# A change to a kernel

A Trainium2 kernel in raw Bass. Each change is traced through the code before it is run; then its result is given, and at the end why.

## The inputs

From the reference program:

~~~python
kernel_name = 'mk_adaln_d1_jaxref_r8_82b8c5'
_drawn_inputs = setup_inputs
def setup_inputs(seed: int=0):
    np.random.seed(seed)
    _w = jnp.asarray
    def _L0_attn_setup():
        import jax, jax.numpy as jnp
        import numpy as np
        NUM_HEADS = 16
        HEAD_DIM = 64
        NEG_INF = -1000000000.0
        def rotary_embedding(x, seq_len, head_dim):
            positions = jnp.arange(seq_len)
            dim_pairs = jnp.arange(0, head_dim, 2)
            freqs = 1.0 / 10000.0 ** (dim_pairs / head_dim)
            angles = positions[:, None] * freqs[None, :]
            cos = jnp.cos(angles)[:, None, :]
            sin = jnp.sin(angles)[:, None, :]
            x1 = x[..., ::2]
            x2 = x[..., 1::2]
            out1 = x1 * cos - x2 * sin
            out2 = x1 * sin + x2 * cos
            return jnp.stack([out1, out2], axis=-1).reshape(x.shape)
        key = jax.random.key(seed)
        k1, k2, k3 = jax.random.split(key, 3)
        batch, seq_len, embed_dim = (2, 256, 128)
        x = jax.random.normal(k1, (batch, seq_len, embed_dim), dtype=jnp.float32)
        W_qkv = jax.random.normal(k2, (embed_dim, 3 * NUM_HEADS * HEAD_DIM), dtype=jnp.float32) * 0.02
        W_out = jax.random.normal(k3, (NUM_HEADS * HEAD_DIM, embed_dim), dtype=jnp.float32) * 0.02
        return {'x': x, 'W_qkv': W_qkv, 'W_out': W_out}
    _L0_attn_in = _L0_attn_setup()
    def _L0_ffn_setup():
        import jax, jax.numpy as jnp
        import numpy as np
        B, S, H, E, K, I = (4, 256, 128, 8, 2, 512)
        GATE_EPS = 1e-06
        LN_EPS = 1e-05
        key = jax.random.key(seed)
        k0, k1, k2, k3 = jax.random.split(key, 4)
        x = jax.random.normal(k0, (B, S, H), jnp.float32)
        gate_w = jax.random.normal(k1, (E, H), jnp.float32) * np.float32(np.sqrt(2.0 / (H + E)))
        expert_bias = jnp.zeros((E,), jnp.float32)
        w_up = jax.random.normal(k2, (E, I, H), jnp.float32) * np.float32(np.sqrt(2.0 / (H + I)))
        w_down = jax.random.normal(k3, (E, H, I), jnp.float32) * np.float32(np.sqrt(2.0 / (H + I)))
        return {'x': x, 'gate_w': gate_w, 'expert_bias': expert_bias, 'w_up': w_up, 'w_down': w_down}
    _L0_ffn_in = _L0_ffn_setup()
    _L0_c = _w((lambda *s: np.random.randn(*s).astype(np.float32) * 0.05)(8, 128))
    _L0_wmod = _w((lambda *s: np.random.randn(*s).astype(np.float32) * 0.05)(128, 6 * 128) * 128 ** (-0.5))
    _d = {'L0_attn_x': _L0_attn_in['x'], 'L0_attn_W_qkv': _L0_attn_in['W_qkv'], 'L0_attn_W_out': _L0_attn_in['W_out'], 'L0_ffn_gate_w': _L0_ffn_in['gate_w'], 'L0_ffn_expert_bias': _L0_ffn_in['expert_bias'], 'L0_ffn_w_up': _L0_ffn_in['w_up'], 'L0_ffn_w_down': _L0_ffn_in['w_down'], 'L0_c': _L0_c, 'L0_wmod': _L0_wmod}
    _x0 = _d['L0_attn_x']
    _d['L0_attn_x'] = jax.random.normal(jax.random.fold_in(jax.random.key(seed), 1), (8, 512, 128), dtype=_x0.dtype)
    del _x0
    return _d
def setup_inputs(seed=0):
    import zlib
    import numpy as np
    out = dict(_drawn_inputs(seed))
    spreads = {'L0_ffn_expert_bias': (0.0, 0.1)}
    factors = {'L0_attn_W_qkv': 5.764, 'L0_attn_W_out': 6.161}
    for name, (base, spread) in spreads.items():
        noise = np.random.default_rng([zlib.crc32(name.encode()), seed]).standard_normal(out[name].shape)
        drawn = base * np.exp(spread * noise) if base else spread * noise
        out[name] = jnp.asarray(drawn.astype(out[name].dtype))
    for name, factor in factors.items():
        out[name] = (out[name] * factor).astype(out[name].dtype)
    return out
~~~

## The kernel

This version passes the check below. Parts that the changes do not touch are left out, as marked.

~~~python
from contextlib import ExitStack
import concourse.bass as bass
from concourse import mybir
F32 = mybir.dt.float32
F32R = mybir.dt.float32r
BF16 = mybir.dt.bfloat16
ACT = mybir.ActivationFunctionType
ALU = mybir.AluOpType
AX = mybir.AxisListType
P = 128
B, S, E = 8, 512, 128
NT = B * S // P
TB = S // P
NH, HD = 16, 64
HP = NH // 2
STEPS = B * HP
NX, I = 8, 512
IC = I // P
NQ = NT // 4
GROUPS = ((0, NQ), (NQ, NT))
WH = NX * I // 2
GATE_EPS, LN_EPS = 1e-6, 1e-5
# ... lines 23 to 25 left out
def wait(engine, semaphore, value):
    if not isinstance(value, int) or value > 0:
        engine.wait_ge(semaphore, value)
def in_pairs(engine, count, body):
    body(0, 0)
    body(1, 1)
    with engine.Fori(1, count // 2) as i:
        body(2 * i, 0)
        body(2 * i + 1, 1)
def adaln_kernel(nc, x_in, w_qkv, w_out, gate_w, expert_bias, w_up, w_down, c_t, w_mod,
                 cos_in, sin_in, ident_in, mask_in, rank_in, out):
    ctx = ExitStack()
    with ctx:
        def sem(name):
            return ctx.enter_context(nc.semaphore(name))
        def sb(scope, name, shape, dt=F32):
            return scope.enter_context(nc.sbuf_tensor(name, shape, dt))
        ps = ctx.enter_context(nc.psum_tensor("ps", [P, 8, 512], F32))
        x_all = sb(ctx, "x_all", [P, NT, E])
        h_hi = sb(ctx, "h_hi", [P, NT * P], F32R)
        h_lo = sb(ctx, "h_lo", [P, NT * P], F32R)
        rows4 = sb(ctx, "rows4", [B, 4, E])
        ident = sb(ctx, "ident", [P, P])
# ... lines 49 to 56 stand in the diff
            sem(n) for n in ("d_x0", "d_x1", "d_x2", "d_x3", "d_late", "d_e0", "d_e1", "d_e2", "d_e3"))
        d_x, d_e = (d_x0, d_x1, d_x2, d_x3), (d_e0, d_e1, d_e2, d_e3)
        def chain(engine, done, base=0):
            count = [base]
            def step(*instructions):
                for ins in instructions:
                    ins.then_inc(done, 1)
                    count[0] = count[0] + 1
                wait(engine, done, count[0])
            return step
        NORM_STEPS = 14
        HALF, OVER_E, EPS, MINUS_HALF, ONE_AND_HALF = range(5)
        NUMBERS = (0.5, 1.0 / E, LN_EPS, -0.5, 1.5)
        def norm_factors(step, e, st, mean_, rstd_, t):
            t0, t1, t2 = t
            def k(i):
                return numbers[:, i, 0:t0.shape[-1]]
            step(e.tensor_tensor(t0, st(1), st(4), op=ALU.subtract),
                 e.tensor_tensor(t1, st(1), st(4), op=ALU.add),
                 e.tensor_tensor(t2, st(2), st(5), op=ALU.add))
            step(e.tensor_tensor(t0, t0, k(HALF), op=ALU.mult),
                 e.tensor_tensor(mean_, t1, k(HALF), op=ALU.mult),
                 e.tensor_tensor(t2, t2, k(OVER_E), op=ALU.mult))
            step(e.tensor_tensor(t0, t0, t0, op=ALU.mult),
                 e.tensor_tensor(t2, t2, k(EPS), op=ALU.add))
            step(e.tensor_tensor(t1, t0, t2, op=ALU.add))
            step(e.tensor_tensor(t2, t1, k(MINUS_HALF), op=ALU.pow))
            step(e.tensor_tensor(t0, t2, t2, op=ALU.mult))
            step(e.tensor_tensor(t0, t0, t1, op=ALU.mult))
# ... lines 86 to 98 stand in the diff
                                      mean[:, bass.ds(b * TB + t, 1)], rstd[:, bass.ds(b * TB + t, 1)],
                                      ALU.subtract, ALU.mult)
            return ins
        att = ctx.enter_context(ExitStack())
        wq_hi = sb(att, "wq_hi", [P, HP * 384], F32R)
        wq_lo = sb(att, "wq_lo", [P, HP * 384], F32R)
        wo = sb(att, "wo", [P, HP * E])
        ga = sb(att, "ga", [P, B, E])
        cos = sb(att, "cos", [P, TB, 256])
        sin = sb(att, "sin", [P, TB, 256])
        ident_b = sb(att, "ident_b", [P, P], BF16)
        mask_b = sb(att, "mask_b", [P, P], BF16)
        with ExitStack() as ph:
            wq_f = sb(ph, "wq_f", [P, HP * 384])
            mask_f = sb(ph, "mask_f", [P, P])
            ct = sb(ph, "ct", [P, 3, B])
            wm = sb(ph, "wm", [P, 6 * E])
            mod1 = sb(ph, "mod1", [P, 2, B])
# ... lines 117 to 126 stand in the diff
                @block.sync
                def _(e):
                    e.dma_start(ct[:, 0, :], c_t).then_inc(d_c, 16)
                    xv = x_in.rearrange("(n p) f -> p n f", p=P)
                    for q in range(4):
                        e.dma_start(x_all[:, NQ * q:NQ * (q + 1), :], xv[:, NQ * q:NQ * (q + 1), :])\
                            .then_inc(d_x[q], 16)
                    e.dma_start(cos[:].rearrange("p t f -> p (t f)"), cos_in).then_inc(d_late, 16)
                    e.dma_start(sin[:].rearrange("p t f -> p (t f)"), sin_in).then_inc(d_late, 16)
                    e.dma_start(wo[:].rearrange("p (h f) -> p h f", h=HP),
                                w_out.rearrange("(h p) f -> p h f", p=P)).then_inc(d_late, 16)
                @block.scalar
                def _(e):
                    e.dma_start(wm[:], w_mod).then_inc(d_m, 16)
                    e.dma_start(ident[:], ident_in).then_inc(d_i, 16)
                    e.dma_start(wq_f[:], w_qkv).then_inc(d_w, 16)
# ... lines 143 to 150 stand in the diff
                    wait(e, s_mod, 2)
                    def batch(b, par):
                        shift, scale = (mod1[:, i, bass.ds(b, 1)] for i in range(2))
                        wait(e, s_tr, b + 1)
                        wait(e, s_lo, b - 1)
                        wait(e, s_pause, b)
                        e.copy(pause[:, 1:2], pause[:, 0:1]).then_inc(s_pause, 1)
                        e.activation(ht[:, par, :], ps[:, par, :], ACT.Identity, bias=shift,
                                     scale=scale).then_inc(s_ht, 1)
                    in_pairs(e, B, batch)
                @block.tensor
                def _(e):
                    wait(e, s_silu, 1)
                    wait(e, d_m, 16)
                    for i in range(2):
                        e.matmul(ps[:, 3, i * B:(i + 1) * B], wm[:, i * E:(i + 1) * E], ct[:, 1, :], start=True,
                                 stop=True).then_inc(s_mm, 1)
                    e.matmul(ps[0:B, 2, :], ct[:, 1, :], wm[:, 2 * E:], start=True, stop=True).then_inc(s_mm, 1)
                    wait(e, d_i, 16)
                    wait(e, s_rows, 1)
                    for b in range(B):
                        mm = e.matmul(ps[:, 4 + b // TB, b % TB * E:(b % TB + 1) * E],
                                      ident[0:B, b:b + 1].to_broadcast([B, P]), rows4[:, 0, :], start=True, stop=True)
                    mm.then_inc(s_gb, 1)
                    def batch(b, par):
                        wait(e, s_xh, b + 1)
                        wait(e, s_ht, b - 1)
                        for t in range(TB):
                            mm = e.transpose(ps[:, par, t * P:(t + 1) * P], xh[:, par, t, :], ident[:])
                        mm.then_inc(s_tr, 1)
                    in_pairs(e, B, batch)
                @block.vector
                def _(e):
                    step = chain(e, s_dve)
                    wait(e, s_exp, 1)
                    step(e.tensor_scalar(ct[:, 1, :], ct[:, 1, :], 1.0, None, ALU.add))
                    step(e.reciprocal(ct[:, 2, :], ct[:, 1, :]))
                    e.tensor_tensor(ct[:, 1, :], ct[:, 0, :], ct[:, 2, :], op=ALU.mult).then_inc(s_silu, 1)
                    def tile_stats(first, last):
                        for n in range(first, last):
                            if n % NQ == 0:
                                wait(e, d_x[n // NQ], 16)
                            e.bn_stats(stats[:, n, :], x_all[:, n, :]).then_inc(s_st, 1)
                    tile_stats(0, NT // 2)
                    wait(e, s_mm, 3)
                    e.tensor_copy(mod1[:, 0, :], ps[:, 3, 0:B]).then_inc(s_mod, 1)
                    e.tensor_scalar(mod1[:, 1, :], ps[:, 3, B:2 * B], 1.0, None, ALU.add).then_inc(s_mod, 1)
                    step(e.tensor_copy(rows4[:].rearrange("b k f -> b (k f)"), ps[0:B, 2, :]))
                    step(e.tensor_scalar(rows4[:, 2, :], rows4[:, 2, :], 1.0, None, ALU.add))
                    for m in (0, 3):
                        src = rows4[:, m, :]
                        step(e.tensor_scalar(gt[:, 0], src, 0.0, 2.0, ALU.is_ge, ALU.mult),
                             e.scalar_tensor_tensor(out=gt[:, 1], in0=src, scalar=-1.0, in1=src,
                                                    op0=ALU.mult, op1=ALU.max))
                        step(e.tensor_scalar(gt[:, 0], gt[:, 0], -1.0, None, ALU.add))
                        ins = e.scalar_tensor_tensor(out=src, in0=gt[:, 1], scalar=0.25, in1=gt[:, 0],
                                                     op0=ALU.max, op1=ALU.mult)
                        if m == 0:
# ... lines 209 to 215 stand in the diff
                        wait(e, s_hi, b + 1)
# ... lines 217 to 228 stand in the diff
                    step(e.tensor_copy(ident_b[:], ident[:]), e.tensor_copy(mask_b[:], mask_f[:]))
                @block.gpsimd
                def _(e):
                    for i, number in enumerate(NUMBERS):
# ... lines 233 to 240 stand in the diff
            hb = [[sb(ph, f"hb{p}{q}", [P, S], F32R) for q in "hl"] for p in range(2)]
            raw = [sb(ph, f"raw{p}", [P, TB, 384]) for p in range(2)]
            rot = sb(ph, "rot", [P, TB, 256])
            qk = sb(ph, "qk", [P, TB, 256])
            qt = [[sb(ph, f"qt{p}{q}", [P, S], F32R) for q in "hl"] for p in range(2)]
            kt = [[sb(ph, f"kt{p}{q}", [P, S], F32R) for q in "hl"] for p in range(2)]
            prob = sb(ph, "prob", [P, 4, S])
            probt = [sb(ph, f"probt{p}", [P, 2, TB, S]) for p in range(2)]
            nmax = sb(ph, "nmax", [P, 2, NU])
            den = sb(ph, "den", [P, 2, NU])
            rden = sb(ph, "rden", [P, NU])
            rrep = sb(ph, "rrep", [P, TB, 2, HD])
            ones = sb(ph, "ones", [P, NU])
            wog = sb(ph, "wog", [P, E])
            ot = sb(ph, "ot", [P, S])
            s_hb = [sem("b_hb0"), sem("b_hb1")]
            (p_prj, p_tr, p_s, p_pt, p_o, p_r, p_out, a_raw, a_hi, a_exp, a_pt, a_r,
             v_max, v_pt, v_cos, v_lo, v_rden, v_ot, v_acc, g_sin, g_rot, g_rep, g_one, g_wo) = (
                sem("b_" + n) for n in (
                    "prj", "tr", "s", "pt", "o", "r", "out", "araw", "ahi", "aexp", "apt",
# ... lines 261 to 269 left out
            def work_bank(k):
                return ps[:, k % 2, :]
            def pe_project(e, n, par, t):
# ... lines 273 to 281 left out
                hi, lo = (hb[nxt][q][:, t * P:(t + 1) * P] for q in range(2))
                e.matmul(o, hi, wq_hi[:, cols], start=True, stop=False)
                e.matmul(o, hi, wq_lo[:, cols], start=False, stop=False)
                e.matmul(o, lo, wq_hi[:, cols], start=False, stop=True).then_inc(p_prj, 1)
            def pe_turn(e, n, which):
# ... lines 287 to 289 left out
                for t in range(TB):
                    mm = e.transpose(work_bank(which)[:, t * P:(t + 1) * P],
                                     qk[:, t, which * P:(which + 1) * P], ident[:])
                mm.then_inc(p_tr, 1)
            def pe_scores(e, n, par, u):
# ... lines 295 to 300 left out
                o = ps[:, bank_s + u % 2, 0:w]
                rows = slice(j * HD, (j + 1) * HD)
                cols = slice(i * P, (i + 1) * P)
                e.matmul(o, qt[par][0][rows, cols], kt[par][0][rows, 0:w], start=True, stop=False)
                e.matmul(o, qt[par][1][rows, cols], kt[par][0][rows, 0:w], start=False, stop=False)
                e.matmul(o, qt[par][0][rows, cols], kt[par][1][rows, 0:w], start=False, stop=False)
                e.matmul(ps[:, bank_s + u % 2, w - P:w], ident_b[:], mask_b[:], start=False,
                         stop=True).then_inc(p_s, 1)
            def pe_turn_prob(e, n, u):
                wait(e, a_exp, NU * n + u + 1)
                wait(e, *(stored(n, u - 2) if u >= 2 else stored(n - 1, NU + u - 2)))
                for kk in range(UNITS[u][1] + 1):
                    mm = e.transpose(ps[:, bank_pt + u % 2, kk * P:(kk + 1) * P],
                                     prob[:, u % 4, kk * P:(kk + 1) * P], ident[:])
                mm.then_inc(p_pt, 1)
            def pe_values(e, n, par):
# ... lines 317 to 319 left out
                for kk in range(TB):
                    for j in range(2):
                        mm = e.matmul(ps[j * HD:(j + 1) * HD, bank_o, kk * P:S],
                                      raw[par][:, kk, 256 + j * HD:256 + (j + 1) * HD],
                                      probt[par][:, j, kk, kk * P:S], start=(kk == 0), stop=(kk == TB - 1))
                mm.then_inc(p_o, 1)
            def pe_turn_sum(e, n):
                wait(e, g_rep, n + 1)
                wait(e, v_acc, n)
                for i in range(TB):
                    mm = e.transpose(ps[:, bank_r, i * P:(i + 1) * P],
                                     rrep[:, i, :, :].rearrange("p j f -> p (j f)"), ident[:])
                mm.then_inc(p_r, 1)
            def pe_out(e, n):
                wait(e, g_wo, n + 1)
                wait(e, v_ot, n + 1)
                for t in range(TB):
                    mm = e.matmul(ps[:, bank_r, t * P:(t + 1) * P], ot[:, t * P:(t + 1) * P],
                                  wog[:], start=True, stop=True)
                mm.then_inc(p_out, 1)
# ... lines 340 to 344 left out
            PE_ORDER = [("scores", 0, NOW), ("scores", 1, NOW), ("turn_prob'", 7, BEFORE), ("project", 0, AFTER),
# ... lines 346 to 348 left out
                        ("scores", 5, NOW), ("turn", 0, AFTER), ("turn", 1, AFTER), ("turn_prob", 4, NOW),
                        ("scores", 6, NOW), ("turn_prob", 5, NOW), ("scores", 7, NOW), ("out", 0, BEFORE),
                        ("turn_prob", 6, NOW)]
            PE_PARTS = {
# ... lines 353 to 359 left out
                "turn": lambda e, n, par, which: pe_turn(e, n, which)}
            def act_raw(e, n, par, t):
# ... lines 362 to 365 left out
                e.copy(raw[1 - par][:, t, :], work_bank(t)[:, 0:384]).then_inc(a_raw, 1)
            def act_hi(e, n, par, which):
# ... lines 368 to 371 left out
                e.copy(dst[:], work_bank(which)).then_inc(a_hi, 1)
            def act_exp(e, n, par, u):
# ... lines 374 to 379 left out
                e.activation(prob[:, u % 4, 0:width(u)], ps[:, bank_s + u % 2, 0:width(u)], ACT.Exp,
                             bias=nmax[:, par, u:u + 1],
                             accum_out=den[:, par, 2 * i + j:2 * i + j + 1]).then_inc(a_exp, 1)
            def store_prob(e, n, par, u, copy):
# ... lines 384 to 387 left out
                copy(probt[par][:, j, 0:i + 1, i * P:(i + 1) * P],
                     ps[:, bank_pt + u % 2, 0:width(u)].rearrange("p (k q) -> p k q", q=P))\
                    .then_inc(stored(0, u)[0], 1)
            def act_r(e, n):
                wait(e, p_r, n + 1)
                wait(e, p_out, n)
                e.copy(ot[:], ps[:, bank_r, :]).then_inc(a_r, 1)
            ACT_ORDER = [("exp", 0, NOW), ("store'", 7, BEFORE), ("exp", 1, NOW), ("raw", 0, AFTER),
                         ("raw", 1, AFTER), ("store", 0, NOW), ("exp", 2, NOW), ("raw", 2, AFTER), ("exp", 3, NOW),
                         ("raw", 3, AFTER), ("sum", 0, BEFORE), ("exp", 4, NOW), ("store", 3, NOW), ("exp", 5, NOW),
                         ("hi", 0, AFTER), ("hi", 1, AFTER), ("store", 4, NOW), ("exp", 6, NOW), ("exp", 7, NOW)]
            ACT_PARTS = {
                "store'": lambda e, n, par, u: store_prob(e, n - 1, 1 - par, u, e.copy),
                "store": lambda e, n, par, u: store_prob(e, n, par, u, e.copy),
                "exp": act_exp,
                "raw": act_raw,
                "sum": lambda e, n, par, _: act_r(e, n - 1),
                "hi": act_hi}
            def dve_max(e, n, par, u):
                wait(e, p_s, NU * n + u + 1)
                e.tensor_reduce(nmax[:, par, u:u + 1], ps[:, bank_s + u % 2, 0:width(u)], AX.X, ALU.max,
                                negate=True).then_inc(v_max, 1)
            def dve_cos(e, n, par, half):
# ... lines 411 to 414 left out
                e.tensor_tensor(qk[:, t, :], raw[1 - par][:, t, 0:256], cos[:, t, :], op=ALU.mult).then_inc(v_cos, 1)
            def dve_lo(e, n, par, which):
                wait(e, a_hi, 2 * (n + 1) + which + 1)
                hi, lo = (qt, kt)[which][1 - par]
                e.tensor_tensor(lo[:], work_bank(which), hi[:], op=ALU.subtract).then_inc(v_lo, 1)
            def dve_rden(e, n, par):
                wait(e, a_exp, NU * (n + 1))
                wait(e, g_rep, n)
                e.reciprocal(rden[:], den[:, par, :]).then_inc(v_rden, 1)
            def dve_ot(e, n):
                wait(e, a_r, n + 1)
                wait(e, p_o, n + 1)
                e.tensor_tensor(ot[:], ps[:, bank_o, :], ot[:], op=ALU.mult).then_inc(v_ot, 1)
            def dve_acc(e, n):
                wait(e, p_out, n + 1)
                wait(e, v_acc, n)
                dst = x_all[:, bass.ds((n // HP) * TB, TB), :]
                e.tensor_tensor(dst, ps[:, bank_r, :].rearrange("p (t f) -> p t f", t=TB), dst,
                                op=ALU.add).then_inc(v_acc, 1)
# ... lines 434 to 446 left out
            def pool_rep(e, n):
                wait(e, v_rden, n + 1)
                wait(e, p_r, n)
                e.tensor_tensor(rrep[:].rearrange("p t j f -> p (t j) f"),
                                rden[:].unsqueeze(2).to_broadcast([P, NU, HD]),
                                ones[:].unsqueeze(2).to_broadcast([P, NU, HD]), op=ALU.mult).then_inc(g_rep, 1)
            def pool_rotate(e, n, par, half):
# ... lines 454 to 459 left out
                for k in range(2):
                    e.tensor_tensor(part(rot, k), part(raw[1 - par], 1 - k), part(sin, k), op=ALU.mult)\
# ... lines 462 to 464 left out
                e.tensor_tensor(qk[:, t, :], qk[:, t, :], rot[:, t, :], op=ALU.add).then_inc(g_rot, 1)
            def pool_wo(e, n):
                wait(e, p_out, n)
                e.tensor_tensor(wog[:], wo[:, bass.ds((n % HP) * E, E)],
                                ga[:, bass.ds(n // HP, 1), :].rearrange("p a f -> p (a f)"),
                                op=ALU.mult).then_inc(g_wo, 1)
# ... lines 471 to 475 left out
            def all_steps(e, table, parts):
# ... lines 477 to 480 left out
                with e.Fori(1, (STEPS - 2) // 2) as i:
# ... lines 482 to 485 left out
            with nc.Block() as block:
                @block.sync
                def _(e):
                    def load(m, par):
                        cols = bass.ds(e.snap((m // HP) * S) if not isinstance(m, int) else (m // HP) * S, S)
                        wait(e, p_prj, 4 * (m - 1))
                        for q, src in enumerate((h_hi, h_lo)):
# ... lines 493 to 499 left out
                    with e.Fori(1, STEPS // 2) as i:
# ... lines 501 to 519 left out
        ffn = ctx.enter_context(ExitStack())
        mod = sb(ffn, "mod", [P, B, 3, E])
        logits = sb(ffn, "logits", [P, NT, NX])
        share = sb(ffn, "share", [P, NT, NX])
        expo = sb(ffn, "expo", [P, NT, NX])
        r8 = sb(ffn, "r8", [P, 2, NT, NX])
        r1 = sb(ffn, "r1", [P, 4, NT])
        best, place, total, under = (r1[:, i, :] for i in range(4))
        rank = sb(ffn, "rank", [P, NX])
        w3_hi, w3_lo = sem("w3_hi"), sem("w3_lo")
        def over(a):
            return a.unsqueeze(2).to_broadcast([P, NT, NX])
        def part(q):
            cols = slice(q % 2 * WH, (q % 2 + 1) * WH)
            return w_raw[:, q % 3, :], (wu, wd)[q // 2][0][:, cols], (wu, wd)[q // 2][1][:, cols]
        wu = [sb(ffn, f"wu{q}", [P, NX * I], F32R) for q in "hl"]
        wd = [sb(ffn, f"wd{q}", [P, NX * IC * E], F32R) for q in "hl"]
        with ExitStack() as ph:
            gate_sb = sb(ph, "gate_sb", [P, NX])
            bias_sb = sb(ph, "bias_sb", [P, NX])
# ... lines 540 to 550 stand in the diff
                e.tensor_tensor(lo, raw_, hi, op=ALU.subtract).then_inc(s_wlo, 1)
            with nc.Block() as block:
                @block.sync
                def _(e):
                    e.dma_start(gate_sb[:], gate_w).then_inc(d_k, 16)
                    e.dma_start(rank[:], rank_in).then_inc(d_k, 16)
                    e.dma_start(bias_sb[:], expert_bias.partition_broadcast(P)).then_inc(d_k, 16)
                    wait(e, s_wlo, 1)
# ... lines 559 to 566 stand in the diff
                def _(e):
                    def high(q):
                        raw_, hi, lo = part(q)
                        wait(e, d_e[q], 16)
# ... lines 571 to 577 stand in the diff
                        wait(e, s_tr, b + 1)
                        wait(e, s_lo, b - 1)
                        wait(e, s_lg, b - 1)
                        wait(e, s_pause, b)
                        e.copy(pause[:, 1:2], pause[:, 0:1]).then_inc(s_pause, 1)
                        e.activation(ht[:, par, :], ps[:, par, :], ACT.Identity, bias=shift,
# ... lines 584 to 598 stand in the diff
                @block.tensor
                def _(e):
# ... lines 601 to 630 stand in the diff
                        e.tensor_copy(h_hi[:, bass.ds(b * S, S)], ht[:, par, :]).then_inc(s_hi, 1)
                        wait(e, s_hi, b + 1)
                        e.tensor_tensor(h_lo[:, bass.ds(b * S, S)], ht[:, par, :], h_hi[:, bass.ds(b * S, S)],
                                        op=ALU.subtract).then_inc(s_lo, 1)
                        wait(e, s_lg, b + 1)
                        e.tensor_tensor(logits[:, bass.ds(b * TB, TB), :],
                                        ps[:, 2 + par, 0:TB * NX].rearrange("p (t x) -> p t x", x=NX),
# ... lines 638 to 649 stand in the diff
                    wait(e, s_lgs, B + 1)
                    e.tensor_tensor(r8[:, 0], logits[:], over(best), op=ALU.subtract).then_inc(s_top, 1)
        with ExitStack() as ph:
            NC = NX * IC
            hf = sb(ph, "hf", [P, 4, S])
            hh = sb(ph, "hh", [P, 4, S], F32R)
            hl = sb(ph, "hl", [P, 4, S], F32R)
            st4 = sb(ph, "st4", [P, TB, 6])
            m4 = sb(ph, "m4", [P, TB])
            r4 = sb(ph, "r4", [P, TB])
            t4 = sb(ph, "t4", [P, 3, TB])
            acc = sb(ph, "acc", [P, NT, E])
            h2 = sb(ph, "h2", [P, TB, E])
            y4 = sb(ph, "y4", [P, TB, E])
            yt = sb(ph, "yt", [P, 2, S])
            (p_up, p_dn, p_ty, a_y, a_ge, a_hi, v_hi, v_lo, v_acc, v_st, v_y, v_xh, g_nf, g_f, g_h, g_y, d_out) = (
                sem("d_" + n) for n in ("up", "dn", "ty", "ay", "ge", "ahi", "hi", "lo", "acc", "st", "y", "vxh", "gnf", "gf", "gh", "gy", "out"))
            s_rt, g_lo = sem("d_rt"), sem("d_glo")
# ... lines 668 to 673 left out
            def router(e):
                rk = rank[:].unsqueeze(1).to_broadcast([P, NT, NX])
                first, t = r8[:, 0], r8[:, 1]
                step = chain(e, s_rt)
                step(e.tensor_reduce(total, expo[:], AX.X, ALU.add),
                     e.scalar_tensor_tensor(out=t, in0=expo[:], scalar=1.0, in1=rk, op0=ALU.is_equal, op1=ALU.mult))
                step(e.tensor_reduce(place, t, AX.X, ALU.max))
                step(e.tensor_tensor(first, rk, over(place), op=ALU.is_equal))
                step(e.scalar_tensor_tensor(out=expo[:], in0=first, scalar=-2.0, in1=expo[:], op0=ALU.mult, op1=ALU.add))
                step(e.tensor_reduce(best, expo[:], AX.X, ALU.max))
                step(e.tensor_tensor(t, expo[:], over(best), op=ALU.is_equal),
                     e.scalar_tensor_tensor(out=under, in0=total, scalar=GATE_EPS, in1=best, op0=ALU.mult, op1=ALU.add))
                step(e.tensor_tensor(t, t, rk, op=ALU.mult),
                     e.tensor_scalar(under, under, 1.0, None, ALU.add))
                step(e.tensor_reduce(place, t, AX.X, ALU.max),
                     e.reciprocal(total, under))
                step(e.tensor_tensor(t, rk, over(place), op=ALU.is_equal))
                step(e.tensor_tensor(t, t, over(best), op=ALU.mult))
                step(e.tensor_tensor(t, t, first, op=ALU.add))
                step(e.tensor_tensor(share[:], t, over(total), op=ALU.mult))
            bank_y, bank_t = 4, 6
            def up(e, n, k):
                g = NC * n + k
                wait(e, a_ge, g - 3)
                o = ps[:, k % 4, :]
# ... lines 699 to 703 left out
            def down(e, n, k):
# ... lines 705 to 712 left out
                w = slice(k * E, (k + 1) * E)
                o = ps[:, bank_y + x % 2, :]
# ... lines 715 to 717 left out
            def turn_y(e, n, x):
                wait(e, a_y, NX * n + x + 1)
                wait(e, v_acc, NX * n + x - 1)
                for t in range(TB):
                    mm = e.transpose(ps[:, bank_t + x % 2, t * P:(t + 1) * P], yt[:, x % 2, t * P:(t + 1) * P],
                                     ident[:])
                mm.then_inc(p_ty, 1)
# ... lines 725 to 741 left out
            def store_y(e, n, x):
                wait(e, p_dn, NC * n + IC * (x + 1))
                wait(e, p_ty, NX * n + x - 1)
                e.copy(yt[:, x % 2, :], ps[:, bank_y + x % 2, :]).then_inc(a_y, 1)
            def act4(e, n, now=True, before=True):
                for k in range(NC):
                    if now:
# ... lines 749 to 753 left out
                        e.activation(hf[:, k % 4, :], ps[:, k % 4, :], ACT.Gelu).then_inc(a_ge, 1)
                        if isinstance(n, int) and n == 0 and k == BY_POOL - 1:
                            wait(e, d_e[3], 16)
                            e.copy(part(3)[1], part(3)[0]).then_inc(w3_hi, 1)
                        if k % 2 or (isinstance(n, int) and n == 0 and k < BY_POOL):
                            wait(e, a_ge, g + 1)
                            wait(e, p_dn, g - 3)
                            e.copy(hh[:, k % 4, :], hf[:, k % 4, :]).then_inc(a_hi, 1)
                    each(k, LAG + 1, now, before, n, lambda m, x: store_y(e, m, x))
            def add_up(e, n, x):
                wait(e, p_ty, NX * n + x + 1)
                wait(e, v_acc, NX * n + x)
                for t in range(TB):
                    dst = acc[:, bass.ds(n * TB + t, 1), :].rearrange("p a f -> p (a f)")
                    src = ps[:, bank_t + x % 2, t * P:(t + 1) * P]
                    wt = share[:, bass.ds(n * TB + t, 1), x:x + 1].rearrange("p a f -> p (a f)")
                    if x == 0:
                        ins = e.tensor_scalar(dst, src, wt, None, ALU.mult)
                    else:
                        ins = e.scalar_tensor_tensor(out=dst, in0=src, scalar=wt, in1=dst, op0=ALU.mult, op1=ALU.add)
                ins.then_inc(v_acc, 1)
            def dve4(e, n, now=True, before=True):
                for k in range(NC):
                    if now and k == 0 and isinstance(n, int) and n == 0:
                        router(e)
                    if now and not (isinstance(n, int) and n == 0 and k < BY_POOL):
# ... lines 780 to 788 left out
                        e.tensor_tensor(hl[:, k % 4, :], hf[:, k % 4, :], hh[:, k % 4, :],
                                        op=ALU.subtract).then_inc(v_lo, 1)
# ... lines 791 to 795 left out
                    if before and k == 6:
# ... lines 797 to 799 left out
                        for t in range(TB):
                            e.bn_stats(st4[:, t, :], acc[:, bass.ds(m * TB + t, 1), :].rearrange("p a f -> p (a f)"))\
                                .then_inc(v_st, 1)
                    if before and k == 13:
# ... lines 804 to 806 left out
                        for t in range(TB):
                            ts = e.tensor_scalar(y4[:, t, :], acc[:, bass.ds(m * TB + t, 1), :].rearrange("p a f -> p (a f)"),
                                                 m4[:, t:t + 1], r4[:, t:t + 1], ALU.subtract, ALU.mult)
                        ts.then_inc(v_y, 1)
            def pool4(e, m):
                rows = bass.ds(m * TB, TB)
                def over(k):
                    return mod[:, bass.ds(m, 1), k:k + 1, :].rearrange("p a c f -> p (a c) f")\
                        .to_broadcast([P, TB, E])
                step = chain(e, g_h, 2 * m)
                wait(e, v_xh, m + 1)
                step(e.tensor_tensor(h2[:], h2[:], over(1), op=ALU.mult))
                step(e.tensor_tensor(h2[:], h2[:], over(0), op=ALU.add))
                wait(e, v_st, TB * (m + 1))
                wait(e, v_y, m)
                norm_factors(chain(e, g_f, NORM_STEPS * m), e, lambda k: st4[:, :, k], m4[:], r4[:],
                             [t4[:, i, :] for i in range(3)]).then_inc(g_nf, 1)
                wait(e, v_y, m + 1)
                step = chain(e, g_y, 3 * m)
                step(e.tensor_tensor(y4[:], y4[:], h2[:], op=ALU.add))
                step(e.tensor_tensor(y4[:], y4[:], over(2), op=ALU.mult))
                step(e.tensor_tensor(x_all[:, rows, :], x_all[:, rows, :], y4[:], op=ALU.add))
# ... lines 829 to 834 left out
            with nc.Block() as block:
# ... lines 836 to 845 left out
                def _(e):
                    for k in range(BY_POOL):
                        wait(e, a_hi, k + 1)
                        wait(e, p_dn, k - 3)
                        e.tensor_tensor(hl[:, k % 4, :], hf[:, k % 4, :], hh[:, k % 4, :],
                                        op=ALU.subtract).then_inc(g_lo, 1)
                    wait(e, w3_hi, 1)
                    e.tensor_tensor(part(3)[2], part(3)[0], part(3)[1], op=ALU.subtract).then_inc(w3_lo, 1)
# ... lines 854 to 857 left out
                def _(e):
                    ov = out.rearrange("(n p) f -> p n f", p=P)
                    with e.Fori(0, B) as m:
                        wait(e, g_y, 3 * m + 3)
                        e.dma_start(ov[:, bass.ds(m * TB, TB), :], x_all[:, bass.ds(m * TB, TB), :]).then_inc(d_out, 16)
                    wait(e, d_out, 16 * B)
# ... lines 864 to 903 left out
~~~

## The check

Each version is built for the chip and then run in the instruction-level simulator with its race detector on. The run must end, and the outputs must be finite and agree with the reference within bounds. A version can fail by a data race, a semaphore race, a deadlock, NaN or inf, wrong values, a read of memory that it has not written, or a refusal by the build. The simulator fills memory that was never written with NaN and refuses most reads of bytes that still belong to an earlier tile. The race detector takes semaphore waits and drains, with what follows from them, as order. Queue order serves between TensorE's matmuls and transposes, except in the row-tile case below; on another engine it does not order a compute instruction's write after an earlier compute instruction's read, whatever the distance. It also counts as data races, when nothing orders them, two engines on one PSUM bank and 32-partition quadrant, reads included; two matmuls from different row tiles of one tiling mode into one bank and quadrant; and two Pool instructions in which different Q7 cores both read or both write the same 16 partitions, the cores being counted from each operand's start partition. A wait on an engine's compute instruction covers its earlier compute instructions. Most reads of SBUF or PSUM bytes last written under another tensor's name are refused, padding included.

## Change 1, to the kernel above

~~~diff
--- before.py
+++ after.py
@@ -49,8 +49,8 @@
         stats = sb(ctx, "stats", [P, NT, 6])
         mean = sb(ctx, "mean", [P, NT])
         rstd = sb(ctx, "rstd", [P, NT])
-        tmp = sb(ctx, "tmp", [P, 3, NT - NQ])
-        numbers = sb(ctx, "numbers", [P, 5, NT - NQ])
+        tmp = sb(ctx, "tmp", [P, 4, NT])
+        numbers = sb(ctx, "numbers", [P, 5, TB])
         pause = sb(ctx, "pause", [P, 2])
         w_raw = sb(ctx, "w_raw", [P, 3, WH])
         (d_x0, d_x1, d_x2, d_x3, d_late, d_e0, d_e1, d_e2, d_e3) = (
@@ -86,13 +86,39 @@
             step(e.tensor_tensor(t0, t0, k(MINUS_HALF), op=ALU.mult))
             step(e.tensor_tensor(t0, t0, k(ONE_AND_HALF), op=ALU.add))
             return e.tensor_tensor(rstd_, t2, t0, op=ALU.mult)
-        def group_factors(e, g, ready, done, finished):
+        def factors_begin(step, e, st, mean_, t):
+            t0, t1, t2 = t
+            step(e.tensor_tensor(t0, st(1), st(4), op=ALU.subtract),
+                 e.tensor_tensor(t1, st(1), st(4), op=ALU.add),
+                 e.tensor_tensor(t2, st(2), st(5), op=ALU.add))
+            step(e.tensor_scalar(mean_, t1, 0.5, None, ALU.mult),
+                 e.tensor_tensor(t0, t0, t0, op=ALU.mult),
+                 e.tensor_scalar(t2, t2, 1.0 / E, LN_EPS, ALU.mult, ALU.add))
+            return e.scalar_tensor_tensor(out=t1, in0=t0, scalar=0.25, in1=t2, op0=ALU.mult, op1=ALU.add)
+        def factors_end(step, e, rstd_, root, t):
+            t0, t1, t2 = t
+            step(e.reciprocal(t2, root))
+            step(e.tensor_tensor(t0, t2, t2, op=ALU.mult))
+            step(e.tensor_tensor(t0, t0, t1, op=ALU.mult))
+            step(e.tensor_scalar(t0, t0, -0.5, 1.5, ALU.mult, ALU.add))
+            return e.tensor_tensor(rstd_, t2, t0, op=ALU.mult)
+        def group(g):
             first, last = GROUPS[g]
             rows = slice(first, last)
-            wait(e, ready, last)
-            wait(e, finished, first // TB)
-            norm_factors(chain(e, done, NORM_STEPS * g), e, lambda k: stats[:, rows, k], mean[:, rows], rstd[:, rows],
-                         [tmp[:, i, 0:last - first] for i in range(3)]).then_inc(finished, (last - first) // TB)
+            return (lambda k: stats[:, rows, k]), mean[:, rows], rstd[:, rows], \
+                [tmp[:, i, rows] for i in range(3)], tmp[:, 3, rows], last
+        def group_begin(e, step, g, s_st, s_var):
+            st, mean_, rstd_, t, root, last = group(g)
+            wait(e, s_st, last)
+            factors_begin(step, e, st, mean_, t).then_inc(s_var, 1)
+        def group_end(e, step, g, s_root):
+            st, mean_, rstd_, t, root, last = group(g)
+            wait(e, s_root, g + 1)
+            step(factors_end(step, e, rstd_, root, t))
+        def group_root(e, g, s_var, s_root):
+            st, mean_, rstd_, t, root, last = group(g)
+            wait(e, s_var, g + 1)
+            e.activation(root, t[1], ACT.Sqrt).then_inc(s_root, 1)
         def normalise(e, b, out_):
             for t in range(TB):
                 ins = e.tensor_scalar(out_[:, t, :], x_all[:, bass.ds(b * TB + t, 1), :].rearrange("p a f -> p (a f)"),
@@ -117,10 +143,10 @@
             gt = sb(ph, "gt", [B, 2, E])
             xh = sb(ph, "xh1", [P, 2, TB, E])
             ht = sb(ph, "ht1", [P, 2, S])
-            (d_c, d_m, d_w, d_i, d_k, s_exp, s_silu, s_mm, s_mod, s_rows, s_ga, s_st, s_dve, s_pool, s_nf, s_xh,
+            (d_c, d_m, d_w, d_i, d_k, s_exp, s_silu, s_mm, s_mod, s_rows, s_ga, s_st, s_dve, s_var, s_root, s_xh,
              s_tr, s_hi, s_ht, s_lo, s_whi, s_wlo, s_gb, s_num, s_pause) = (
                 sem("a_" + n) for n in (
-                    "dc", "dm", "dw", "di", "dk", "exp", "silu", "mm", "mod", "rows", "ga", "st", "dve", "pool", "nf",
+                    "dc", "dm", "dw", "di", "dk", "exp", "silu", "mm", "mod", "rows", "ga", "st", "dve", "var", "root",
                     "xh", "tr", "hi", "ht", "lo", "whi", "wlo", "gb",
                     "num", "pause"))
             with nc.Block() as block:
@@ -143,8 +169,10 @@
                     e.dma_start(mask_f[:], mask_in).then_inc(d_k, 16)
                     wait(e, d_c, 16)
                     e.activation(ct[:, 1, :], ct[:, 0, :], ACT.Exp, scale=-1.0).then_inc(s_exp, 1)
+                    group_root(e, 0, s_var, s_root)
                     wait(e, d_w, 16)
                     e.copy(wq_hi[:], wq_f[:]).then_inc(s_whi, 1)
+                    group_root(e, 1, s_var, s_root)
                     wait(e, s_gb, 1)
                     e.copy(ga[:].rearrange("p b f -> p (b f)"),
                            ps[:, 4:6, :].rearrange("p b f -> p (b f)")).then_inc(s_ga, 1)
@@ -209,7 +237,11 @@
                             step(ins)
                         else:
                             ins.then_inc(s_rows, 1)
+                    group_begin(e, step, 0, s_st, s_var)
+                    wait(e, s_var, 1)
+                    group_end(e, step, 0, s_root)
                     tile_stats(NT // 2, NT)
+                    group_begin(e, step, 1, s_st, s_var)
                     def low(b, par):
                         wait(e, s_ht, b + 1)
                         e.tensor_copy(h_hi[:, bass.ds(b * S, S)], ht[:, par, :]).then_inc(s_hi, 1)
@@ -217,12 +249,16 @@
                         e.tensor_tensor(h_lo[:, bass.ds(b * S, S)], ht[:, par, :], h_hi[:, bass.ds(b * S, S)],
                                         op=ALU.subtract).then_inc(s_lo, 1)
                     def batch(b, par):
-                        wait(e, s_nf, b + 1)
                         wait(e, s_tr, b - 1)
                         normalise(e, b, xh[:, par]).then_inc(s_xh, 1)
                         if not isinstance(b, int) or b > 0:
                             low(b - 1, 1 - par)
-                    in_pairs(e, B, batch)
+                    batch(0, 0)
+                    batch(1, 1)
+                    group_end(e, step, 1, s_root)
+                    with e.Fori(1, B // 2) as i:
+                        batch(2 * i, 0)
+                        batch(2 * i + 1, 1)
                     low(B - 1, (B - 1) % 2)
                     wait(e, d_i, 16)
                     wait(e, d_k, 16)
@@ -233,8 +269,6 @@
                         e.memset(numbers[:, i, :], number).then_inc(s_num, 1)
                     e.memset(pause[:], 0.0).then_inc(s_num, 1)
                     wait(e, s_num, 6)
-                    for g in range(len(GROUPS)):
-                        group_factors(e, g, s_st, s_pool, s_nf)
                     wait(e, s_whi, 1)
                     e.tensor_tensor(wq_lo[:], wq_f[:], wq_hi[:], op=ALU.subtract).then_inc(s_wlo, 1)
         with ExitStack() as ph:
@@ -540,11 +574,12 @@
             modt = sb(ph, "modt", [P, 2, B])
             xh = sb(ph, "xh3", [P, 2, TB, E])
             ht = sb(ph, "ht3", [P, 2, S])
-            (d_k, s_st, s_dve, s_pool, s_nf, s_rt, s_rtc, s_mb, s_mbc, s_xh, s_tr, s_hi, s_ht, s_lo, s_lg, s_lgs,
+            (d_k, s_st, s_dve, s_var, s_root, s_rt, s_rtc, s_mb, s_mbc, s_xh, s_tr, s_hi, s_ht, s_lo, s_lg, s_lgs,
              s_whi, s_wlo, s_top, s_e,
              s_pause) = (
-                sem("c_" + n) for n in ("dk", "st", "dve", "pool", "nf", "rt", "rtc", "mb", "mbc", "xh", "tr", "hi",
+                sem("c_" + n) for n in ("dk", "st", "dve", "var", "root", "rt", "rtc", "mb", "mbc", "xh", "tr", "hi",
                                         "ht", "lo", "lg", "lgs", "whi", "wlo", "top", "e", "pause"))
+            EARLY = 5
             def low_weight(e, q):
                 raw_, hi, lo = part(q)
                 wait(e, s_whi, q + 1)
@@ -559,8 +594,6 @@
                     e.dma_start(w_raw[:, 0, :], w_down[:, WH:]).then_inc(d_e[3], 16)
                 @block.gpsimd
                 def _(e):
-                    for g in range(len(GROUPS)):
-                        group_factors(e, g, s_st, s_pool, s_nf)
                     for q in range(3):
                         low_weight(e, q)
                 @block.scalar
@@ -571,7 +604,15 @@
                         e.copy(hi, raw_).then_inc(s_whi, 1)
                     wait(e, s_rt, 1)
                     e.copy(modt[:].rearrange("p k b -> p (k b)"), ps[:, 7, 0:2 * B]).then_inc(s_rtc, 1)
+                    group_root(e, 0, s_var, s_root)
                     high(0)
+                    group_root(e, 1, s_var, s_root)
+                    def spread(first, last):
+                        for b in range(first, last):
+                            wait(e, s_mb, b + 1)
+                            e.copy(mod[:, b, :, :].rearrange("p k f -> p (k f)"), ps[:, 4 + b % 3, 0:3 * E])\
+                                .then_inc(s_mbc, 1)
+                    spread(0, EARLY)
                     wait(e, s_rtc, 1)
                     def batch(b, par):
                         shift, scale = (modt[:, i, bass.ds(b, 1)] for i in range(2))
@@ -584,15 +625,12 @@
                                      scale=scale).then_inc(s_ht, 1)
                     batch(0, 0)
                     batch(1, 1)
+                    spread(EARLY, B)
                     high(1)
                     high(2)
                     with e.Fori(1, B // 2) as i:
                         batch(2 * i, 0)
                         batch(2 * i + 1, 1)
-                    for b in range(B):
-                        wait(e, s_mb, b + 1)
-                        e.copy(mod[:, b, :, :].rearrange("p k f -> p (k f)"), ps[:, 4 + b % 3, 0:3 * E])\
-                            .then_inc(s_mbc, 1)
                     wait(e, s_top, 1)
                     e.activation(expo[:].rearrange("p n x -> p (n x)"), r8[:, 0].rearrange("p n x -> p (n x)"),
                                  ACT.Exp).then_inc(s_e, 1)
@@ -601,30 +639,50 @@
                     for i in range(2):
                         mm = e.transpose(ps[:, 7, i * B:(i + 1) * B], rows4[:, 1 + i, :], ident[0:B, 0:B])
                     mm.then_inc(s_rt, 1)
-                    wait(e, d_k, 48)
-                    def batch(b, par):
+                    def spread(first, last):
+                        for b in range(first, last):
+                            wait(e, s_mbc, b - 2)
+                            e.matmul(ps[:, 4 + b % 3, 0:3 * E], ident[0:B, b:b + 1].to_broadcast([B, P]),
+                                     rows4[:, 1:4, :].rearrange("b k f -> b (k f)"), start=True, stop=True)\
+                                .then_inc(s_mb, 1)
+                    def turn(b, par):
                         wait(e, s_xh, b + 1)
                         wait(e, s_ht, b - 1)
                         for t in range(TB):
                             mm = e.transpose(ps[:, par, t * P:(t + 1) * P], xh[:, par, t, :], ident[:])
                         mm.then_inc(s_tr, 1)
+                    def gate(b, par):
                         wait(e, s_ht, b + 1)
                         wait(e, s_lgs, b - 1)
                         for t in range(TB):
                             mm = e.matmul(ps[:, 2 + par, t * NX:(t + 1) * NX], ht[:, par, t * P:(t + 1) * P],
                                           gate_sb[:], start=True, stop=True)
                         mm.then_inc(s_lg, 1)
-                    in_pairs(e, B, batch)
-                    for b in range(B):
-                        wait(e, s_mbc, b - 2)
-                        e.matmul(ps[:, 4 + b % 3, 0:3 * E], ident[0:B, b:b + 1].to_broadcast([B, P]),
-                                 rows4[:, 1:4, :].rearrange("b k f -> b (k f)"), start=True, stop=True)\
-                            .then_inc(s_mb, 1)
+                    spread(0, EARLY)
+                    wait(e, d_k, 48)
+                    turn(0, 0)
+                    turn(1, 1)
+                    gate(0, 0)
+                    spread(EARLY, B)
+                    gate(1, 1)
+                    turn(2, 0)
+                    turn(3, 1)
+                    gate(2, 0)
+                    with e.Fori(2, B // 2) as i:
+                        turn(2 * i, 0)
+                        gate(2 * i - 1, 1)
+                        turn(2 * i + 1, 1)
+                        gate(2 * i, 0)
+                    gate(B - 1, (B - 1) % 2)
                 @block.vector
                 def _(e):
                     step = chain(e, s_dve)
-                    for n in range(NT):
-                        e.bn_stats(stats[:, n, :], x_all[:, n, :]).then_inc(s_st, 1)
+                    for g, (first, last) in enumerate(GROUPS):
+                        for n in range(first, last):
+                            e.bn_stats(stats[:, n, :], x_all[:, n, :]).then_inc(s_st, 1)
+                        group_begin(e, step, g, s_st, s_var)
+                    wait(e, s_var, 2)
+                    group_end(e, step, 0, s_root)
                     wait(e, d_k, 48)
                     def low(b, par):
                         wait(e, s_ht, b + 1)
@@ -638,12 +696,16 @@
                                         bias_sb[:].unsqueeze(1).to_broadcast([P, TB, NX]),
                                         op=ALU.add).then_inc(s_lgs, 1)
                     def batch(b, par):
-                        wait(e, s_nf, b + 1)
                         wait(e, s_tr, b - 1)
                         normalise(e, b, xh[:, par]).then_inc(s_xh, 1)
                         if not isinstance(b, int) or b > 0:
                             low(b - 1, 1 - par)
-                    in_pairs(e, B, batch)
+                    batch(0, 0)
+                    batch(1, 1)
+                    group_end(e, step, 1, s_root)
+                    with e.Fori(1, B // 2) as i:
+                        batch(2 * i, 0)
+                        batch(2 * i + 1, 1)
                     low(B - 1, (B - 1) % 2)
                     wait(e, s_lgs, B)
                     e.tensor_reduce(best, logits[:], AX.X, ALU.max).then_inc(s_lgs, 1)
~~~

### Trace

1. Hunks in order.
- Buffers: `tmp` becomes [P,4,32] and `numbers` [P,5,4].
- Helpers: `group_factors` goes; `factors_begin`, `factors_end`, `group`, `group_begin`, `group_end` and `group_root` come, using `stats`, `mean`, `rstd`, `tmp` and semaphores `s_var`, `s_root`.
- Phase a: `s_pool` and `s_nf` are replaced. ScalarE gets two `group_root` calls. VectorE gets begin/end calls, loses `wait(e, s_nf, b + 1)`, and unrolls `in_pairs`. Pool loses the `group_factors` loop.
- Phase c: the same replacement, plus the `mod` spreading (banks 4 to 6, `s_mb`, `s_mbc`) moved early and the TensorE batch split into `turn` and `gate`.

2. Sizes. `tmp` goes from 72 to 128 fp32 per partition and `numbers` from 120 to 20, so 192 words become 148. Is `numbers` still wide enough for `k(i)`? The remaining `norm_factors` caller is `pool4` with `t4[:, i, :]` of width TB = 4, and `numbers[:, i, 0:4]` fits exactly.

3. Arithmetic. `factors_begin` takes t0 = a-b, t1 = a+b and t2 = the sum of the two second moments. It then forms mean = 0.5·t1, t0², and t2/128 + eps, and last t1 = 0.25·t0² + t2. The old path squared 0.5·(a-b), which is the same number. `factors_end` takes t2 = 1/root, then t2·(1.5 - 0.5·t2²·t1), one Newton step as before. The loose square root of ScalarE, for which the Trainium skill gives a 65536 ULP budget, is corrected by that step. Values agree.

4. Hazards within a group. Each stage is closed by `step`, which waits on `s_dve`. The final t1 write increments `s_var`; ScalarE waits on `s_var` ≥ g+1 and increments `s_root`; VectorE waits on `s_root` ≥ g+1 before `reciprocal(t2, root)`. So t0, t1 and t2 are ordered through that round trip. Groups use columns 0:8 and 8:32 of `tmp`, hence no overlap. `mean` is waited for by its own `step`, `rstd` by the `step` in `group_end`. Closed.

5. Progress in phase a. ScalarE: Exp, root 0 (needs `s_var` 1), `wq_hi`, root 1 (`s_var` 2), `ga`, then batches. VectorE: statistics 0..15, mods, rows, begin 0, end 0 (needs root 0), statistics 16..31, begin 1, batch 0, batch 1 with `low(0)` (needs `s_ht` 1, after root 1, whose `s_var` 2 is already out). TensorE's `s_gb` needs `s_rows`, given before begin 0. End 1 then needs `s_root` 2. Batches 0 and 1 read columns 0..7, which end 0 has written; batch 2 reads 8..11 after end 1. No cycle.

6. Waits that went with the removed Pool block. Before: Pool issued the memsets of `numbers` and `pause`, then `wait(e, s_num, 6)`, then `group_factors`, whose last instruction incremented `s_nf`. VectorE waited on `s_nf` before `normalise`, which incremented `s_xh`. TensorE waited on `s_xh` before its transposes, which incremented `s_tr`. ScalarE waited on `s_tr` ≥ b+1 before `e.copy(pause[:, 1:2], pause[:, 0:1])`. That chain carried the order from `e.memset(pause[:], 0.0)` to the copy.

7. Does another wait still carry that order? After the change Pool's outgoing increments in this block are `s_num` and, at the end, `s_wlo`.
- ScalarE: its printed waits are `d_c`, `s_var`, `d_w`, `s_gb`, `s_mod`, `s_tr`, `s_lo` and `s_pause`. The hunk at 143 covers that whole stretch up to `wait(e, s_mod, 2)`; none is on `s_num` or `s_wlo`.
- `s_var`, `s_mod` and `s_lo` come from VectorE, which waits on `s_exp`, `d_x`, `s_mm`, `s_var`, `s_root`, `s_st`, `s_dve`, `s_ht`, `s_hi` and `s_tr`; the tail waits `d_i` and `d_k` come later. None comes from Pool.
- `s_gb` and `s_tr` come from TensorE, which waits on `s_silu`, `d_m`, `d_i`, `s_rows`, `s_xh` and `s_ht`. None comes from Pool.
- Sync's DMAs wait on nothing from Pool.

No path leads from Pool to ScalarE before the copy. In trip b = 0, `wait(e, s_pause, 0)` is no wait at all. The copy reads column 0 of `pause`, written by Pool's memset, and writes column 1, which the same memset writes. That is an unordered read after write and an unordered write after write on SBUF. The Trainium skill states that engines run in parallel and synchronise only through semaphores.

8. Could timing turn this into a read of unwritten memory first? Pool's memsets start with the block, while ScalarE arrives after DMAs, statistics and transposes. The memset lands long before in practice, so the missing order shows as a race and not as NaN. The copy's value is not otherwise used in the printed lines.

9. Phase c, briefly. The `pause` copies there are in a later block, and `numbers` is read later by Pool itself. TensorE spread 0..4 waits on `s_mbc` ≥ b-2, met by ScalarE's spread 0..4 after root 1, whose `s_var` 2 VectorE gives without waiting for ScalarE. Turns 0 and 1, gate 0 (`s_ht` 1), spread 5..7 and gate 1 follow; ScalarE does batches 0 and 1 before its spread 5..7. Middle trip i = 2: turn 4 needs `s_xh` 5, which VectorE gives after `low(2)`, met by gate 2; gate 3 and turn 5 follow; gate 4 needs `s_lgs` ≥ 3. Last: gate 7 after the loop. Banks 0/1, 2/3, 4 to 6 and 7 stay apart. No fault stands out.

10. Weighing. Arithmetic, progress and phase c hold. The removed `s_nf` chain was also the only printed order between Pool's memset of `pause` and ScalarE's first pause copy; the missing order exists on every schedule. The forecast is a data race on `pause` in the first phase.

Verdict before the run: it fails with a data race (chance of passing: 5 in 100).

### Result

The version failed with a data race.

~~~text
RaceCondition: Single-core race (core 0)
READ(pause) without proper synchronization with prior op WRITE(pause) which is Pool instruction #10, but this READ is only synchronized with Pool instructions through #4.
Prior Instruction I-477 :  PL Memset out=[dt.float32@pause_set:[[2, 128], [1, 2]]] mode=Const constant=0  update:S[a_num]++1
Current Instruction I-78 : ACT TensorCopy wait:S[a_tr]>=1 out=[dt.float32@pause_set+1:[[2, 128], [1, 1]]] in=[dt.float32@pause_set:[[2, 128], [1, 1]]]  update:S[a_pause]++1
~~~

## Trying a fix

Step 7 found this fault: the message pairs Pool's `Memset` of `pause`, #10, with ScalarE's copy waiting on `a_tr` ≥ 1, ordered only through Pool #4. ScalarE needs a wait on all six `s_num` increments before its batches; phase c's copies lie beyond a block boundary.

~~~diff
--- before.py
+++ after.py
@@ -177,4 +177,5 @@
                     e.copy(ga[:].rearrange("p b f -> p (b f)"),
                            ps[:, 4:6, :].rearrange("p b f -> p (b f)")).then_inc(s_ga, 1)
+                    wait(e, s_num, 6)
                     wait(e, s_mod, 2)
                     def batch(b, par):
~~~

Five memsets of `numbers` and one of `pause` raise `s_num` to exactly 6, so the wait covers the memset for both the read and the write of the first copy; `s_pause` orders later copies. Pool issues the memsets without waiting on ScalarE, so no cycle arises, and no buffer grows. The remaining risk is a fault that this race hid, chiefly in the reordered `spread`, `turn` and `gate` of phase c, whose counts hold when recounted. Chance of passing: 88 in 100.

The patched version passed the check.

The passing run confirms that the patch cures the missing order; the patched version was not run on a chip. The wait adds little beyond the need: `pause` is the sixth memset, so a count of 6 is the one that covers it, and the five for `numbers` come along. No part of the change is given up.

## Why change 1 failed

The rule that decides the case is the Trainium skill's: engines run in parallel and only semaphores order them. Before the change, the chain through `s_nf`, `s_xh` and `s_tr` protected these lines.

On a chip the order would be equally missing. Harm to results was not run and looks unlikely: the memset is issued early, and the printed code reads the copied value nowhere.

The trace in hindsight. The forecast was right. Step 7 decided it by following every printed path into ScalarE and finding none from Pool; step 6 had named the removed chain.

The pass of the patched version bears out, in the simulator, step 9's claim of progress in phase c and step 3's claim that the values agree within the bounds.

To carry over. When work is moved off an engine and its semaphore removed, list every other access of that engine (here a memset of a small scratch tensor) whose order with another engine's read or write of the same bytes came only through that semaphore's chain.
